# Rework of the preamble: load order, transpose ring depth, PSUM bank assignment for the folded weights, and moving the weight splits to GpSimd

A Trainium2 kernel in raw Bass, reviewed for correctness before it was run.

## The reference

~~~python
import numpy as np
import jax
import jax.numpy as jnp
def _softmax(x, axis=-1):
    return jax.nn.softmax(x, axis=axis)
def _gelu(x):
    return jax.nn.gelu(x, approximate=True)
def _silu(x):
    return jax.nn.silu(x)
def _sigmoid(x):
    return jax.nn.sigmoid(x)
def _layernorm(x, axis=-1, eps=1e-05):
    m = jnp.mean(x, axis=axis, keepdims=True)
    v = jnp.var(x, axis=axis, keepdims=True)
    return (x - m) / jnp.sqrt(v + eps)
def _scatter_add(tgt, idx, src, axis=0):
    return tgt.at[idx].add(src)
def _segment_sum(src, seg, n):
    return jax.ops.segment_sum(src, seg, n)
kernel_name = 'mk_xattn_seq_d1_seqx_r2_f7251e'
def setup_inputs(seed: int=0):
    np.random.seed(seed)
    _w = jnp.asarray
    def _rec_inputs():
        import jax
        import jax.numpy as jnp
        _rk = jax.random.key(seed)
        x = -0.000125 + 0.9999 * jax.random.normal(jax.random.fold_in(_rk, 1), (8, 512, 1024), jnp.float32)
        _lenS = 512 - jax.random.randint(jax.random.fold_in(_rk, 7), (8,), 0, max(1, 512 // 4) + 1, jnp.int32)
        _lenS2 = 512 - jax.random.randint(jax.random.fold_in(_rk, 8), (8,), 0, max(1, 512 // 4) + 1, jnp.int32)
        _ctx_2048P = jax.random.normal(jax.random.fold_in(_rk, 11), (8, 16, 1024), jnp.float32)
        _ctx_2048c = jax.random.dirichlet(jax.random.fold_in(_rk, 511), 0.3 * jnp.ones((16,), jnp.float32), (8, 512))
        _ctx_2048t = jnp.einsum('bsk,bkd->bsd', _ctx_2048c, _ctx_2048P)
        _ctx_2048t = _ctx_2048t * jax.lax.rsqrt(jnp.mean(jnp.square(_ctx_2048t)) + 1e-12) * 0.953939
        ctx_2048 = -1.52775e-05 + 0.999936 * (_ctx_2048t + 0.3 * jax.random.normal(jax.random.fold_in(_rk, 611), (8, 512, 1024), jnp.float32))
        return (x, ctx_2048)
    x, ctx_2048 = _rec_inputs()
    def _L0_xattn_setup():
        import jax, jax.numpy as jnp
        import numpy as np
        B, C, CI, N = (16, 512, 256, 1024)
        EPS = 1e-05
        def _conv1x1(w, b, x):
            return jnp.einsum('oc,bcn->bon', w, x) + b[None, :, None]
        key = jax.random.key(seed)
        ks = jax.random.split(key, 14)
        s = 0.02
        return {'x': jax.random.normal(ks[0], (B, C, N), jnp.float32), 'x_2': jax.random.normal(ks[1], (B, C, N), jnp.float32), 'theta_w': jax.random.normal(ks[2], (CI, C), jnp.float32) * s, 'theta_b': jax.random.normal(ks[3], (CI,), jnp.float32) * s, 'phi_w': jax.random.normal(ks[4], (CI, C), jnp.float32) * s, 'phi_b': jax.random.normal(ks[5], (CI,), jnp.float32) * s, 'g_w': jax.random.normal(ks[6], (CI, C), jnp.float32) * s, 'g_b': jax.random.normal(ks[7], (CI,), jnp.float32) * s, 'w_w': jax.random.normal(ks[8], (C, CI), jnp.float32) * s, 'w_b': jax.random.normal(ks[9], (C,), jnp.float32) * s, 'bn_gamma': jax.random.normal(ks[10], (C,), jnp.float32), 'bn_beta': jax.random.normal(ks[11], (C,), jnp.float32), 'bn_mean': jax.random.normal(ks[12], (C,), jnp.float32), 'bn_var': jax.random.uniform(ks[13], (C,), jnp.float32, 0.5, 1.5)}
    _L0_xattn_all = _L0_xattn_setup()
    _L0_xattn_in = {k: v for k, v in _L0_xattn_all.items() if k in ('theta_w', 'theta_b', 'phi_w', 'phi_b', 'g_w', 'g_b', 'w_w', 'w_b', 'bn_gamma', 'bn_beta', 'bn_mean', 'bn_var')}
    del _L0_xattn_all
    return {'x': x, 'ctx_2048': ctx_2048, 'L0_xattn_theta_w': _L0_xattn_in['theta_w'], 'L0_xattn_theta_b': _L0_xattn_in['theta_b'], 'L0_xattn_phi_w': _L0_xattn_in['phi_w'], 'L0_xattn_phi_b': _L0_xattn_in['phi_b'], 'L0_xattn_g_w': _L0_xattn_in['g_w'], 'L0_xattn_g_b': _L0_xattn_in['g_b'], 'L0_xattn_w_w': _L0_xattn_in['w_w'], 'L0_xattn_w_b': _L0_xattn_in['w_b'], 'L0_xattn_bn_gamma': _L0_xattn_in['bn_gamma'], 'L0_xattn_bn_beta': _L0_xattn_in['bn_beta'], 'L0_xattn_bn_mean': _L0_xattn_in['bn_mean'], 'L0_xattn_bn_var': _L0_xattn_in['bn_var']}
def reference(x, ctx_2048, L0_xattn_theta_w, L0_xattn_theta_b, L0_xattn_phi_w, L0_xattn_phi_b, L0_xattn_g_w, L0_xattn_g_b, L0_xattn_w_w, L0_xattn_w_b, L0_xattn_bn_gamma, L0_xattn_bn_beta, L0_xattn_bn_mean, L0_xattn_bn_var):
    import jax
    import jax.numpy as jnp
    def _L0_xattn_ref(x, x_2, theta_w, theta_b, phi_w, phi_b, g_w, g_b, w_w, w_b, bn_gamma, bn_beta, bn_mean, bn_var):
        import jax, jax.numpy as jnp
        import numpy as np
        B, C, CI, N = (16, 512, 256, 1024)
        EPS = 1e-05
        def _conv1x1(w, b, x):
            return jnp.einsum('oc,bcn->bon', w, x) + b[None, :, None]
        g_x = _conv1x1(g_w, g_b, x_2).transpose(0, 2, 1)
        theta_x = _conv1x1(theta_w, theta_b, x).transpose(0, 2, 1)
        phi_x = _conv1x1(phi_w, phi_b, x_2)
        W = jnp.einsum('bnc,bcm->bnm', theta_x, phi_x) / phi_x.shape[-1]
        y = jnp.einsum('bnm,bmc->bnc', W, g_x).transpose(0, 2, 1)
        wy = _conv1x1(w_w, w_b, y)
        inv_std = jax.lax.rsqrt(bn_var + EPS)
        wy = bn_gamma[None, :, None] * (wy - bn_mean[None, :, None]) * inv_std[None, :, None] + bn_beta[None, :, None]
        return wy + x
    x = _L0_xattn_ref(x, ctx_2048, L0_xattn_theta_w, L0_xattn_theta_b, L0_xattn_phi_w, L0_xattn_phi_b, L0_xattn_g_w, L0_xattn_g_b, L0_xattn_w_w, L0_xattn_w_b, L0_xattn_bn_gamma, L0_xattn_bn_beta, L0_xattn_bn_mean, L0_xattn_bn_var)
    return x
_drawn_inputs = setup_inputs
def setup_inputs(seed=0):
    import zlib
    import numpy as np
    out = dict(_drawn_inputs(seed))
    spreads = {}
    factors = {'L0_xattn_theta_b': 8.0, 'L0_xattn_phi_b': 8.0, 'L0_xattn_g_b': 8.0, 'L0_xattn_w_b': 4.83}
    for name, (base, spread) in spreads.items():
        noise = np.random.default_rng([zlib.crc32(name.encode()), seed]).standard_normal(out[name].shape)
        drawn = base * np.exp(spread * noise) if base else spread * noise
        out[name] = jnp.asarray(drawn.astype(out[name].dtype))
    for name, factor in factors.items():
        out[name] = (out[name] * factor).astype(out[name].dtype)
    return out
~~~

## The kernel before

This version passed the check below.

~~~python
from contextlib import ExitStack
import concourse.bass as bass
from concourse import mybir
P = 128
BANKS = 8
BANK = 512
def xattn(nc, x, ctx_in, theta_wT, phi_wT, g_w, w_wT, columns, rows, out):
    f32 = mybir.dt.float32
    f32r = mybir.dt.float32r
    ALU = mybir.AluOpType
    ACT = mybir.ActivationFunctionType
    B, C, N = x.shape
    CI = theta_wT.shape[1]
    CB, IB, NB = C // P, CI // P, N // P
    NH = N // BANK
    Q = 32
    QUARTERS = P // Q
    NQ = N // QUARTERS
    EPS = 1e-5
    SLOTS = 4
    OUTS = CB * NH
    BW = P + 2
    THETA_B, PHI_B, G_B = 0, IB, 2 * IB
    W_B, MEAN, BETA, GAMMA, VAR = (3 * IB + n * CB for n in range(5))
    COLS = columns.shape[1]
    TASKS = (["S0", "S1", "S2", "S3", "theta0", "mirror0", "mirror1", "theta1"]
             + ["T0", "T1", "T2", "T3", "L0", "L1", "theta2", "theta3"] + [f"out{n}" for n in range(OUTS)])
    PER_BATCH = len(TASKS)
    def done(b, task):
        return PER_BATCH * b + BANKS + TASKS.index(task) + 1
    def half_of(n):
        return n // (2 * NH) * 2 + n % 2, n // 2 % NH
    def reusable(b, task):
        return done(b, task) - BANKS
    S_BLOCKS = [slice(0, 3), slice(1, 4), slice(2, 4), slice(0, 4, 3)]
    WHOLE = [(slice(1, 3), slice(1, 3)), (slice(2, 4), slice(1, 3)), (slice(3, 4), slice(1, 2)), (slice(0, 1), slice(0, 1))]
    MIRRORS = [[(0, 1), (0, 2), (1, 2)], [(1, 3), (2, 3), (3, 0)]]
    V_AFTER = (0, 3, 5, 7)
    with ExitStack() as ctx:
        def sb(name, shape, dt=f32):
            return ctx.enter_context(nc.sbuf_tensor(name, shape, dt))
        def sem(name):
            return ctx.enter_context(nc.semaphore(name))
        Z = sb("Z", [P, C // Q, NQ])
        X = sb("X", [P, CB, N])
        XH, XL = sb("XH", [P, CB, N], f32r), sb("XL", [P, CB, N], f32r)
        ZTH, ZTL = sb("ZTH", [P, NB, CB, BW], f32r), sb("ZTL", [P, NB, CB, BW], f32r)
        ring = sb("ring", [P, 2, C])
        full = sb("full", [P, CB, CB, P])
        SH, SL = sb("SH", [P, CB, CB, P], f32r), sb("SL", [P, CB, CB, P], f32r)
        thH, thL = sb("thH", [P, IB, N], f32r), sb("thL", [P, IB, N], f32r)
        TH, TL = sb("TH", [P, CB, CI], f32r), sb("TL", [P, CB, CI], f32r)
        LH, LL = sb("LH", [P, IB, C], f32r), sb("LL", [P, IB, C], f32r)
        stage = sb("stage", [P, SLOTS, BANK])
        phiT = sb("phiT", [P, CB, CI])
        phiTH, phiTL = sb("phiTH", [P, CB, CI], f32r), sb("phiTL", [P, CB, CI], f32r)
        thetaTH, thetaTL = sb("thetaTH", [P, CB, CI], f32r), sb("thetaTL", [P, CB, CI], f32r)
        VH, VL = sb("VH", [P, CB, C], f32r), sb("VL", [P, CB, C], f32r)
        cols = sb("cols", [P, COLS])
        phi_b_row = sb("phi_b_row", [P, CI])
        h_row = sb("h_row", [P, C])
        ident = sb("ident", [P, P])
        ones = sb("ones", [P, P])
        zsum = sb("zsum", [P, CB])
        phi_sum_parts = sb("phi_sum_parts", [P, CI])
        phi_sum = sb("phi_sum", [P, IB])
        shift = sb("shift", [P, CB])
        scale = sb("scale", [P, CB])
        newton = sb("newton", [P, 3, CB])
        full_rows = full[:, :, :, :].rearrange("p a b c -> p a (b c)")
        T_full = full_rows[:, 0:2, :].rearrange("p a (b i) -> p (a b) i", i=CI)
        L_full = full_rows[:, 2:4, :]
        gw_raw, wwT_raw = stage[:, 0:IB, :], stage[:, IB:2 * IB, :]
        h_parts = full_rows[:, 0:IB, :]
        thetaT_raw = full_rows[:, 2:4, :].rearrange("p a (b i) -> p (a b) i", i=CI)
        bank = [ctx.enter_context(nc.psum_tensor(f"bank{i}", [P, BANK], f32)) for i in range(BANKS)]
        def bank_of(task):
            return bank[TASKS.index(task) % BANKS]
        params_loaded, thetaT_loaded, phiT_loaded = sem("params_loaded"), sem("thetaT_loaded"), sem("phiT_loaded")
        slot_moved = [sem(f"slot_moved{i}") for i in range(SLOTS)]
        z_loaded = [sem(f"z_loaded{a}") for a in range(QUARTERS)]
        x_loaded = [sem(f"x_loaded{j}") for j in range(CB)]
        ident_zeroed, ident_made, ones_made = sem("ident_zeroed"), sem("ident_made"), sem("ones_made")
        var_ready, rooted, chained = sem("var_ready"), sem("rooted"), sem("chained")
        scales_made, h_parts_made = sem("scales_made"), sem("h_parts_made")
        z_half_loaded = [sem(f"z_half_loaded{a}") for a in range(QUARTERS)]
        scaled = sem("scaled")
        v_rounded, w_rounded = sem("v_rounded"), sem("w_rounded")
        theta_w_split, phi_w_split = sem("theta_w_split"), sem("phi_w_split")
        filled, drained = sem("filled"), sem("drained")
        zt_made, zt_rounded, zt_split = sem("zt_made"), sem("zt_rounded"), sem("zt_split")
        x_rounded, x_split = sem("x_rounded"), sem("x_split")
        s_rounded, mirror_rounded, theta_rounded = sem("s_rounded"), sem("mirror_rounded"), sem("theta_rounded")
        parts_step, phi_summed = sem("parts_step"), sem("phi_summed")
        t_rounded, t_split, l_rounded, l_split = sem("t_rounded"), sem("t_split"), sem("l_rounded"), sem("l_split")
        PARTS = ((0, 0), (0, 1), (1, 0))
        ZT, XX, SS, THETA, TT, LX = (ZTH, ZTL), (XH, XL), (SH, SL), (thH, thL), (TH, TL), (LH, LL)
        THETA_W, PHI_W, VV = (thetaTH, thetaTL), (phiTH, phiTL), (VH, VL)
        def ring_blocks(n):
            return ring[:, n % 2, :].rearrange("p (a c) -> p a c", c=P)
        def s_row(t, i):
            return t[:, i, S_BLOCKS[i], :]
        def s_bank(i):
            n = len(range(CB)[S_BLOCKS[i]])
            return bank_of(f"S{i}")[:, 0:n * BW].rearrange("p (a c) -> p a c", c=BW)
        def mirrored(t, n):
            bk = bank_of(f"mirror{n}")[:, 0:3 * P].rearrange("p (a c) -> p a c", c=P)
            if n == 0:
                return (t[:, 1:3, 0, :], bk[:, 0:2, :]), (t[:, 2, 1, :], bk[:, 2, :])
            return (t[:, 3, 1:3, :], bk[:, 0:2, :]), (t[:, 0, 3, :], bk[:, 2, :])
        block = ctx.enter_context(nc.Block())
        @block.sync
        def _(sp):
            def load_z(b):
                for a in range(QUARTERS):
                    sp.dma_start(Z[a * Q:(a + 1) * Q, :, :],
                                 ctx_in[b, :, a * NQ:(a + 1) * NQ].rearrange("(g q) n -> q g n", q=Q)
                                 ).then_inc(z_loaded[a], 16)
            def load_x(b, j):
                sp.dma_start(X[:, j, :], x[b, j * P:(j + 1) * P, :]).then_inc(x_loaded[j], 16)
            def store(b, n):
                j, h = half_of(n)
                sp.dma_start(out[b, j * P:(j + 1) * P, h * BANK:(h + 1) * BANK],
                             stage[:, n % SLOTS, :]).then_inc(slot_moved[n % SLOTS], 16)
            sp.dma_start(cols[:, :], columns).then_inc(params_loaded, 16)
            for m in range(IB):
                sp.dma_start(wwT_raw[:, m, :], w_wT[m * P:(m + 1) * P, :]).then_inc(slot_moved[IB + m], 16)
                sp.dma_start(gw_raw[:, m, :], g_w[m * P:(m + 1) * P, :]).then_inc(slot_moved[m], 16)
            for half, loaded in ((0, z_half_loaded), (1, z_loaded)):
                for a in range(QUARTERS):
                    at = half * NQ // 2
                    sp.dma_start(Z[a * Q:(a + 1) * Q, :, at:at + NQ // 2],
                                 ctx_in[0, :, a * NQ + at:a * NQ + at + NQ // 2].rearrange("(g q) n -> q g n", q=Q)
                                 ).then_inc(loaded[a], 16)
            for j in range(CB):
                load_x(0, j)
            sp.dma_start(thetaT_raw, theta_wT.rearrange("(a p) i -> p a i", p=P)).then_inc(thetaT_loaded, 16)
            sp.dma_start(phiT[:, :, :], phi_wT.rearrange("(a p) i -> p a i", p=P)).then_inc(phiT_loaded, 16)
            sp.dma_start(phi_b_row[:, :], rows.to_broadcast([P, CI])).then_inc(phiT_loaded, 16)
            with sp.Fori(0, B - 1) as b:
                sp.wait_ge(zt_made, NB * b + NB)
                load_z(b + 1)
                for n in range(OUTS):
                    sp.wait_ge(drained, done(b, f"out{n}"))
                    store(b, n)
                    j, h = half_of(n)
                    if h == NH - 1:
                        load_x(b + 1, j)
            for n in range(OUTS):
                sp.wait_ge(drained, done(B - 1, f"out{n}"))
                store(B - 1, n)
            for i in range(SLOTS):
                sp.wait_ge(slot_moved[i], 16 * (1 + B * OUTS // SLOTS))
        @block.gpsimd
        def _(pool):
            nc.gpsimd.memset(ident[:, :], 0.0).then_inc(ident_zeroed, 1)
            nc.gpsimd.memset(ones[:, :], 1.0).then_inc(ones_made, 1)
            pool.wait_ge(ident_zeroed, 1)
            nc.gpsimd.affine_select(out=ident[:, :], in_=ident[:, :], compare_op=ALU.not_equal, fill=1.0, base=0,
                                    pattern=[[-1, P]], channel_multiplier=1).then_inc(ident_made, 1)
        @block.scalar
        def _(act):
            def round_zt(b, n):
                act.wait_ge(zt_made, NB * b + n + 1)
                nc.scalar.copy(ZTH[:, n, :, 0:P], ring_blocks(n)).then_inc(zt_rounded, 1)
            def round_x(b, j):
                act.wait_ge(x_loaded[j], 16 * b + 16)
                nc.scalar.copy(XH[:, j, :], X[:, j, :]).then_inc(x_rounded, 1)
            def round_s(b, i):
                act.wait_ge(filled, done(b, f"S{i}"))
                blocks, at = WHOLE[i]
                nc.scalar.copy(zsum[:, i:i + 1], s_bank(i)[:, 0, P:P + 1])
                nc.scalar.copy(full[:, i, blocks, :], s_bank(i)[:, at, 0:P])
                nc.scalar.copy(s_row(SH, i), s_bank(i)[:, :, 0:P]).then_inc(s_rounded, 1)
            def round_theta(b, n):
                m, h = n % IB, n // IB
                act.wait_ge(filled, done(b, f"theta{n}"))
                nc.scalar.activation(thH[:, m, h * BANK:(h + 1) * BANK], bank_of(f"theta{n}")[:, :],
                                     ACT.Identity, bias=cols[:, THETA_B + m:THETA_B + m + 1]).then_inc(theta_rounded, 1)
            def round_mirror(b, n):
                act.wait_ge(filled, done(b, f"mirror{n}"))
                for place, made in mirrored(SH, n):
                    last = nc.scalar.copy(place, made)
                last.then_inc(mirror_rounded, 1)
            def round_t(b, i):
                act.wait_ge(drained, done(b, f"T{i}"))
                nc.scalar.copy(TH[:, i, :], T_full[:, i, :]).then_inc(t_rounded, 1)
            def round_l(b, m):
                act.wait_ge(drained, done(b, f"L{m}"))
                nc.scalar.copy(LH[:, m, :], L_full[:, m, :]).then_inc(l_rounded, 1)
            def scale_out(b, n):
                j, _ = half_of(n)
                act.wait_ge(filled, done(b, f"out{n}"))
                act.wait_ge(slot_moved[n % SLOTS], 16 * (OUTS // SLOTS) * b + 16 * (n // SLOTS + 1))
                nc.scalar.activation(stage[:, n % SLOTS, :], bank_of(f"out{n}")[:, :], ACT.Identity,
                                     bias=shift[:, j:j + 1], scale=scale[:, j:j + 1]).then_inc(scaled, 1)
            def batch(b, last):
                def round_next_zt(n):
                    if not last:
                        round_zt(b + 1, n)
                round_s(b, 0)
                round_x(b, 0)
                round_x(b, 1)
                round_s(b, 1)
                round_x(b, 2)
                round_x(b, 3)
                round_s(b, 2)
                round_s(b, 3)
                round_next_zt(0)
                round_next_zt(1)
                round_theta(b, 0)
                round_mirror(b, 0)
                round_mirror(b, 1)
                round_theta(b, 1)
                for i in range(CB):
                    round_t(b, i)
                    if i < CB - 1:
                        round_next_zt(2 + i)
                round_next_zt(5)
                round_next_zt(6)
                round_next_zt(7)
                round_l(b, 0)
                round_l(b, 1)
                round_theta(b, 2)
                round_theta(b, 3)
                for n in range(OUTS):
                    scale_out(b, n)
            act.wait_ge(var_ready, 1)
            nc.scalar.activation(newton[:, 1, :], newton[:, 0, :], ACT.Sqrt).then_inc(rooted, 1)
            for n in range(NB):
                round_zt(0, n)
                if n in V_AFTER:
                    i = V_AFTER.index(n)
                    act.wait_ge(filled, i + 1)
                    nc.scalar.copy(VH[:, i, :], bank[i][:, :]).then_inc(v_rounded, 1)
            act.wait_ge(thetaT_loaded, 16)
            nc.scalar.copy(thetaTH[:, :, :], thetaT_raw).then_inc(w_rounded, 1)
            act.wait_ge(phiT_loaded, 32)
            nc.scalar.copy(phiTH[:, :, :], phiT[:, :, :]).then_inc(w_rounded, 1)
            act.wait_ge(theta_w_split, 1)
            act.wait_ge(scales_made, 1)
            with act.Fori(0, B - 1) as b:
                batch(b, False)
            batch(B - 1, True)
        @block.vector
        def _(dve):
            links = [0]
            def link(instruction):
                links[0] += 1
                instruction.then_inc(chained, 1)
                dve.wait_ge(chained, links[0])
            def low(dst, whole, high):
                return nc.vector.tensor_tensor(dst, whole, high.bitcast(f32), ALU.subtract)
            def make_zt(b, n, first=False):
                if not first:
                    dve.wait_ge(zt_split, NB * b + n - 1)
                nc.vector.transpose(ring[:, n % 2, :].rearrange("p (g q) -> p g q", q=Q),
                                    Z[:, :, n * Q:(n + 1) * Q]).then_inc(zt_made, 1)
            def split_zt(b, n):
                dve.wait_ge(zt_rounded, NB * b + n + 1)
                low(ZTL[:, n, :, 0:P], ring_blocks(n), ZTH[:, n, :, 0:P]).then_inc(zt_split, 1)
            def split_x(b, j):
                dve.wait_ge(x_rounded, CB * b + j + 1)
                low(XL[:, j, :], X[:, j, :], XH[:, j, :]).then_inc(x_split, 1)
            def split_s(b, i):
                dve.wait_ge(s_rounded, CB * b + i + 1)
                low(s_row(SL, i), s_bank(i)[:, :, 0:P], s_row(SH, i)).then_inc(drained, 1)
            def sum_phi(b, j):
                if j == 0:
                    nc.vector.tensor_scalar(phi_sum_parts[:, :], phiT[:, 0, :], zsum[:, 0:1], None,
                                            ALU.mult).then_inc(parts_step, 1)
                    return
                dve.wait_ge(parts_step, CB * b + j)
                nc.vector.scalar_tensor_tensor(out=phi_sum_parts[:, :], in0=phiT[:, j, :], scalar=zsum[:, j:j + 1],
                                               in1=phi_sum_parts[:, :], op0=ALU.mult,
                                               op1=ALU.add).then_inc(parts_step, 1)
            def split_theta(b, n):
                m, h = n % IB, n // IB
                part = slice(h * BANK, (h + 1) * BANK)
                dve.wait_ge(theta_rounded, IB * NH * b + n + 1)
                nc.vector.scalar_tensor_tensor(out=thL[:, m, part], in0=bank_of(f"theta{n}")[:, :],
                                               scalar=cols[:, THETA_B + m:THETA_B + m + 1],
                                               in1=thH[:, m, part].bitcast(f32),
                                               op0=ALU.add, op1=ALU.subtract).then_inc(drained, 1)
            def split_mirror(b, n):
                dve.wait_ge(mirror_rounded, 2 * b + n + 1)
                for (place, made), (high, _) in zip(mirrored(SL, n), mirrored(SH, n)):
                    last = low(place, made, high)
                last.then_inc(drained, 1)
            def whole_t(b, i):
                dve.wait_ge(filled, done(b, f"T{i}"))
                if i == CB - 1:
                    nc.vector.scalar_tensor_tensor(out=phi_sum[:, :], in0=cols[:, PHI_B:PHI_B + IB], scalar=float(N),
                                                   in1=bank_of(f"T{i}")[:, CI:CI + IB],
                                                   op0=ALU.mult, op1=ALU.add).then_inc(phi_summed, 1)
                nc.vector.scalar_tensor_tensor(out=T_full[:, i, :], in0=phi_b_row[:, :], scalar=zsum[:, i:i + 1],
                                               in1=bank_of(f"T{i}")[:, 0:CI],
                                               op0=ALU.mult, op1=ALU.add).then_inc(drained, 1)
            def split_t(b, i):
                dve.wait_ge(t_rounded, CB * b + i + 1)
                low(TL[:, i, :], T_full[:, i, :], TH[:, i, :]).then_inc(t_split, 1)
            def whole_l(b, m):
                dve.wait_ge(filled, done(b, f"L{m}"))
                nc.vector.scalar_tensor_tensor(out=L_full[:, m, :], in0=h_row[:, :], scalar=phi_sum[:, m:m + 1],
                                               in1=bank_of(f"L{m}")[:, :],
                                               op0=ALU.mult, op1=ALU.add).then_inc(drained, 1)
            def split_l(b, m):
                dve.wait_ge(l_rounded, IB * b + m + 1)
                low(LL[:, m, :], L_full[:, m, :], LH[:, m, :]).then_inc(l_split, 1)
            def add_up(b, n):
                j, h = half_of(n)
                dve.wait_ge(scaled, OUTS * b + n + 1)
                nc.vector.tensor_tensor(stage[:, n % SLOTS, :], stage[:, n % SLOTS, :],
                                        X[:, j, h * BANK:(h + 1) * BANK], ALU.add).then_inc(drained, 1)
            def batch(b, last):
                def make_next_zt(n):
                    if last:
                        return
                    if n == 0:
                        for a in range(QUARTERS):
                            dve.wait_ge(z_loaded[a], 16 * b + 32)
                    make_zt(b + 1, n)
                def split_next_zt(n):
                    if not last:
                        split_zt(b + 1, n)
                split_s(b, 0)
                sum_phi(b, 0)
                split_x(b, 0)
                split_x(b, 1)
                split_s(b, 1)
                sum_phi(b, 1)
                split_x(b, 2)
                split_x(b, 3)
                split_s(b, 2)
                sum_phi(b, 2)
                split_s(b, 3)
                sum_phi(b, 3)
                make_next_zt(0)
                make_next_zt(1)
                split_theta(b, 0)
                split_mirror(b, 0)
                split_mirror(b, 1)
                split_next_zt(0)
                split_next_zt(1)
                split_theta(b, 1)
                whole_t(b, 0)
                make_next_zt(2)
                split_t(b, 0)
                whole_t(b, 1)
                make_next_zt(3)
                split_t(b, 1)
                whole_t(b, 2)
                split_next_zt(2)
                make_next_zt(4)
                split_t(b, 2)
                whole_t(b, 3)
                split_t(b, 3)
                for n in (5, 6, 7):
                    split_next_zt(n - 2)
                    make_next_zt(n)
                dve.wait_ge(phi_summed, b + 1)
                whole_l(b, 0)
                whole_l(b, 1)
                split_l(b, 0)
                split_l(b, 1)
                split_next_zt(6)
                split_next_zt(7)
                split_theta(b, 2)
                split_theta(b, 3)
                for n in range(OUTS):
                    add_up(b, n)
            def split_v(i):
                dve.wait_ge(v_rounded, i + 1)
                low(VL[:, i, :], bank[i][:, :], VH[:, i, :]).then_inc(drained, 1)
            dve.wait_ge(params_loaded, 16)
            v, root, r = (newton[:, n, :] for n in range(3))
            nc.vector.tensor_scalar(v, cols[:, VAR:VAR + CB], EPS, None, ALU.add).then_inc(var_ready, 1)
            for t, value in ((ZTH, 1.0), (ZTL, 0.0)):
                nc.vector.memset(t[:, :, :, P:BW].bitcast(f32), value)
            dve.wait_ge(rooted, 1)
            link(nc.vector.reciprocal(r, root))
            link(nc.vector.tensor_tensor(root, r, r, ALU.mult))
            link(nc.vector.tensor_tensor(root, root, v, ALU.mult))
            link(nc.vector.tensor_scalar(root, root, -0.5, 1.5, ALU.mult, ALU.add))
            link(nc.vector.tensor_tensor(r, r, root, ALU.mult))
            link(nc.vector.tensor_tensor(r, r, cols[:, GAMMA:GAMMA + CB], ALU.mult))
            link(nc.vector.tensor_tensor(shift[:, :], cols[:, W_B:W_B + CB], cols[:, MEAN:MEAN + CB], ALU.subtract))
            link(nc.vector.tensor_tensor(shift[:, :], shift[:, :], r, ALU.mult))
            link(nc.vector.tensor_tensor(shift[:, :], shift[:, :], cols[:, BETA:BETA + CB], ALU.add))
            nc.vector.tensor_scalar(scale[:, :], r, 1.0 / N, None, ALU.mult).then_inc(scales_made, 1)
            dve.wait_ge(slot_moved[IB], 16)
            link(nc.vector.tensor_scalar(h_parts[:, 0, :], wwT_raw[:, 0, :], cols[:, G_B:G_B + 1], None, ALU.mult))
            dve.wait_ge(slot_moved[IB + 1], 16)
            nc.vector.scalar_tensor_tensor(out=h_parts[:, 1, :], in0=wwT_raw[:, 1, :], scalar=cols[:, G_B + 1:G_B + 2],
                                           in1=h_parts[:, 0, :], op0=ALU.mult, op1=ALU.add).then_inc(h_parts_made, 1)
            for n in range(NB):
                for a in range(QUARTERS):
                    if n == 0:
                        dve.wait_ge(z_half_loaded[a], 16)
                    if n == NB // 2:
                        dve.wait_ge(z_loaded[a], 16)
                make_zt(0, n, first=n < 2)
                if n > 0:
                    split_zt(0, n - 1)
                if n == V_AFTER[0] + 1:
                    split_v(0)
            split_zt(0, NB - 1)
            for i in range(1, CB):
                split_v(i)
            dve.wait_ge(filled, BANKS)
            nc.vector.tensor_copy(h_row[:, :], bank[CB][:, :]).then_inc(drained, BANKS - CB)
            dve.wait_ge(w_rounded, 1)
            low(thetaTL[:, :, :], thetaT_raw, thetaTH[:, :, :]).then_inc(theta_w_split, 1)
            dve.wait_ge(w_rounded, 2)
            low(phiTL[:, :, :], phiT[:, :, :], phiTH[:, :, :]).then_inc(phi_w_split, 1)
            with dve.Fori(0, B - 1) as b:
                batch(b, False)
            batch(B - 1, True)
        @block.tensor
        def _(pe):
            def product(dst, blocks):
                for n, (stationary, moving) in enumerate(blocks):
                    for q, (s, m) in enumerate(PARTS):
                        last = nc.tensor.matmul(dst, stationary(s), moving(m), start=(n == 0 and q == 0),
                                                stop=(n == len(blocks) - 1 and q == len(PARTS) - 1))
                return last
            def gram(b, i):
                pe.wait_ge(drained, reusable(b, f"S{i}"))
                for n in range(NB):
                    if i == 0:
                        pe.wait_ge(zt_split, NB * b + n + 1)
                    for q, (s, m) in enumerate(PARTS):
                        mm = nc.tensor.matmul(s_bank(i), ZT[s][:, n, i, 0:P], ZT[m][:, n, S_BLOCKS[i], :],
                                              start=(n == 0 and q == 0), stop=(n == NB - 1 and q == 2))
                mm.then_inc(filled, 1)
            def theta(b, n):
                m, h = n % IB, n // IB
                pe.wait_ge(drained, reusable(b, f"theta{n}"))
                product(bank_of(f"theta{n}")[:, :],
                        [(lambda s, j=j: THETA_W[s][:, j, m * P:(m + 1) * P],
                          lambda q, j=j: XX[q][:, j, h * BANK:(h + 1) * BANK]) for j in range(CB)]).then_inc(filled, 1)
            def mirror(b, n):
                pe.wait_ge(drained, reusable(b, f"mirror{n}"))
                pe.wait_ge(drained, done(b, f"S{MIRRORS[n][-1][0]}"))
                for q, (i, j) in enumerate(MIRRORS[n]):
                    mm = nc.tensor.transpose(bank_of(f"mirror{n}")[:, q * P:(q + 1) * P],
                                             full[:, i, j, :], ident[:, :])
                mm.then_inc(filled, 1)
            def batch(b):
                for i in range(CB):
                    gram(b, i)
                pe.wait_ge(theta_w_split, 1)
                pe.wait_ge(x_split, CB * b + CB)
                theta(b, 0)
                mirror(b, 0)
                mirror(b, 1)
                theta(b, 1)
                pe.wait_ge(phi_w_split, 1)
                for i in range(CB):
                    if i < 2:
                        pe.wait_ge(drained, done(b, f"mirror{i}"))
                    mm = product(bank_of(f"T{i}")[:, 0:CI],
                                 [(lambda s, j=j: SS[s][:, j, i, :],
                                   lambda q, j=j: PHI_W[q][:, j, :]) for j in range(CB)])
                    if i == CB - 1:
                        pe.wait_ge(parts_step, CB * b + CB)
                        for m in range(IB):
                            mm = nc.tensor.matmul(bank_of(f"T{i}")[:, CI + m:CI + m + 1],
                                                  phi_sum_parts[:, m * P:(m + 1) * P], ones[:, 0:1],
                                                  start=True, stop=True)
                    mm.then_inc(filled, 1)
                pe.wait_ge(drained, reusable(b, "L1"))
                for j in range(CB):
                    pe.wait_ge(t_split, CB * b + j + 1)
                    for m in range(IB):
                        for q, (s, v) in enumerate(PARTS):
                            mm = nc.tensor.matmul(bank_of(f"L{m}")[:, :], TT[s][:, j, m * P:(m + 1) * P],
                                                  VV[v][:, j, :], start=(j == 0 and q == 0), stop=(j == CB - 1 and q == 2))
                        if j == CB - 1:
                            mm.then_inc(filled, 1)
                theta(b, 2)
                theta(b, 3)
                for n in range(OUTS):
                    pe.wait_ge(drained, reusable(b, f"out{n}"))
                    if n == 0:
                        pe.wait_ge(l_split, IB * b + IB)
                    if n == 2:
                        pe.wait_ge(drained, done(b, "theta3"))
                    j, h = half_of(n)
                    product(bank_of(f"out{n}")[:, :],
                            [(lambda s, m=m: LX[s][:, m, j * P:(j + 1) * P],
                              lambda q, m=m: THETA[q][:, m, h * BANK:(h + 1) * BANK]) for m in range(IB)]).then_inc(filled, 1)
            for i in range(CB):
                for m in range(IB):
                    if i == 0:
                        pe.wait_ge(slot_moved[m], 16)
                        pe.wait_ge(slot_moved[IB + m], 16)
                    mm = nc.tensor.matmul(bank[i][:, :], gw_raw[:, m, i * P:(i + 1) * P], wwT_raw[:, m, :],
                                          start=(m == 0), stop=(m == IB - 1))
                mm.then_inc(filled, 1)
            pe.wait_ge(ones_made, 1)
            pe.wait_ge(h_parts_made, 1)
            nc.tensor.matmul(bank[CB][:, :], ones[:, :], h_parts[:, 1, :], start=True, stop=True
                             ).then_inc(filled, BANKS - CB)
            pe.wait_ge(ident_made, 1)
            with pe.Fori(0, B - 1) as b:
                batch(b)
            batch(B - 1)
def kernel(**inputs):
    import numpy as np
    import concourse.bacc as bacc
    from concourse.bass_utils import run_bass_kernel_spmd
    def of(name):
        return np.ascontiguousarray(inputs[name])
    def blocks(name):
        return of(f"L0_xattn_{name}").reshape(-1, P).T
    x = of("x")
    columns = np.concatenate([blocks(n) for n in
                              ("theta_b", "phi_b", "g_b", "w_b", "bn_mean", "bn_beta", "bn_gamma", "bn_var")], axis=1)
    rows = of("L0_xattn_phi_b")[None, :]
    arrays = {
        "x": x,
        "ctx": of("ctx_2048"),
        "theta_wT": np.ascontiguousarray(of("L0_xattn_theta_w").T),
        "phi_wT": np.ascontiguousarray(of("L0_xattn_phi_w").T),
        "g_w": of("L0_xattn_g_w"),
        "w_wT": np.ascontiguousarray(of("L0_xattn_w_w").T),
        "columns": np.ascontiguousarray(columns),
        "rows": np.ascontiguousarray(rows),
    }
    nc = bacc.Bacc("TRN2", target_bir_lowering=False, num_devices=1)
    args = [nc.dram_tensor(f"{name}_dram", a.shape, mybir.dt.from_np(a.dtype), kind="ExternalInput").ap()
            for name, a in arrays.items()]
    args.append(nc.dram_tensor("out_dram", x.shape, mybir.dt.from_np(x.dtype), kind="ExternalOutput").ap())
    xattn(nc, *args)
    r = run_bass_kernel_spmd(nc, [{f"{name}_dram": a for name, a in arrays.items()}], core_ids=[0])
    return r.results[0]["out_dram"]
~~~

## The change

The change shortens the time before the first batch can start. The small weights for V and the first half of the context are loaded first. V is built in banks 4 to 7 with the h row in bank 3, so the S grams can use banks 0 to 3 early, and the low parts of theta and phi are computed on GpSimd instead of the busy Vector engine. The transpose ring grows from two slots to three so that transposes run further ahead of their rounding and splitting.

~~~diff
--- before.py
+++ after.py
@@ -19,8 +19,10 @@
     EPS = 1e-5
     SLOTS = 4
     OUTS = CB * NH
     BW = P + 2
+    RING = 3
+    V_BANK = BANKS - CB
     THETA_B, PHI_B, G_B = 0, IB, 2 * IB
     W_B, MEAN, BETA, GAMMA, VAR = (3 * IB + n * CB for n in range(5))
     COLS = columns.shape[1]
     TASKS = (["S0", "S1", "S2", "S3", "theta0", "mirror0", "mirror1", "theta1"]
@@ -34,9 +36,8 @@
         return done(b, task) - BANKS
     S_BLOCKS = [slice(0, 3), slice(1, 4), slice(2, 4), slice(0, 4, 3)]
     WHOLE = [(slice(1, 3), slice(1, 3)), (slice(2, 4), slice(1, 3)), (slice(3, 4), slice(1, 2)), (slice(0, 1), slice(0, 1))]
     MIRRORS = [[(0, 1), (0, 2), (1, 2)], [(1, 3), (2, 3), (3, 0)]]
-    V_AFTER = (0, 3, 5, 7)
     with ExitStack() as ctx:
         def sb(name, shape, dt=f32):
             return ctx.enter_context(nc.sbuf_tensor(name, shape, dt))
         def sem(name):
@@ -44,9 +45,9 @@
         Z = sb("Z", [P, C // Q, NQ])
         X = sb("X", [P, CB, N])
         XH, XL = sb("XH", [P, CB, N], f32r), sb("XL", [P, CB, N], f32r)
         ZTH, ZTL = sb("ZTH", [P, NB, CB, BW], f32r), sb("ZTL", [P, NB, CB, BW], f32r)
-        ring = sb("ring", [P, 2, C])
+        ring = sb("ring", [P, RING, C])
         full = sb("full", [P, CB, CB, P])
         SH, SL = sb("SH", [P, CB, CB, P], f32r), sb("SL", [P, CB, CB, P], f32r)
         thH, thL = sb("thH", [P, IB, N], f32r), sb("thL", [P, IB, N], f32r)
         TH, TL = sb("TH", [P, CB, CI], f32r), sb("TL", [P, CB, CI], f32r)
@@ -96,9 +97,9 @@
         PARTS = ((0, 0), (0, 1), (1, 0))
         ZT, XX, SS, THETA, TT, LX = (ZTH, ZTL), (XH, XL), (SH, SL), (thH, thL), (TH, TL), (LH, LL)
         THETA_W, PHI_W, VV = (thetaTH, thetaTL), (phiTH, phiTL), (VH, VL)
         def ring_blocks(n):
-            return ring[:, n % 2, :].rearrange("p (a c) -> p a c", c=P)
+            return ring[:, n % RING, :].rearrange("p (a c) -> p a c", c=P)
         def s_row(t, i):
             return t[:, i, S_BLOCKS[i], :]
         def s_bank(i):
             n = len(range(CB)[S_BLOCKS[i]])
@@ -121,23 +122,29 @@
             def store(b, n):
                 j, h = half_of(n)
                 sp.dma_start(out[b, j * P:(j + 1) * P, h * BANK:(h + 1) * BANK],
                              stage[:, n % SLOTS, :]).then_inc(slot_moved[n % SLOTS], 16)
-            sp.dma_start(cols[:, :], columns).then_inc(params_loaded, 16)
-            for m in range(IB):
+            def load_weights_of_v(m):
+                sp.dma_start(gw_raw[:, m, :], g_w[m * P:(m + 1) * P, :]).then_inc(slot_moved[m], 16)
                 sp.dma_start(wwT_raw[:, m, :], w_wT[m * P:(m + 1) * P, :]).then_inc(slot_moved[IB + m], 16)
-                sp.dma_start(gw_raw[:, m, :], g_w[m * P:(m + 1) * P, :]).then_inc(slot_moved[m], 16)
-            for half, loaded in ((0, z_half_loaded), (1, z_loaded)):
+            def load_first_z(half, loaded):
                 for a in range(QUARTERS):
                     at = half * NQ // 2
                     sp.dma_start(Z[a * Q:(a + 1) * Q, :, at:at + NQ // 2],
                                  ctx_in[0, :, a * NQ + at:a * NQ + at + NQ // 2].rearrange("(g q) n -> q g n", q=Q)
                                  ).then_inc(loaded[a], 16)
-            for j in range(CB):
-                load_x(0, j)
+            load_weights_of_v(0)
+            sp.dma_start(cols[:, :], columns).then_inc(params_loaded, 16)
+            load_first_z(0, z_half_loaded)
+            load_weights_of_v(1)
+            load_first_z(1, z_loaded)
             sp.dma_start(thetaT_raw, theta_wT.rearrange("(a p) i -> p a i", p=P)).then_inc(thetaT_loaded, 16)
+            load_x(0, 0)
+            load_x(0, 1)
             sp.dma_start(phiT[:, :, :], phi_wT.rearrange("(a p) i -> p a i", p=P)).then_inc(phiT_loaded, 16)
             sp.dma_start(phi_b_row[:, :], rows.to_broadcast([P, CI])).then_inc(phiT_loaded, 16)
+            load_x(0, 2)
+            load_x(0, 3)
             with sp.Fori(0, B - 1) as b:
                 sp.wait_ge(zt_made, NB * b + NB)
                 load_z(b + 1)
                 for n in range(OUTS):
@@ -157,8 +164,13 @@
             nc.gpsimd.memset(ones[:, :], 1.0).then_inc(ones_made, 1)
             pool.wait_ge(ident_zeroed, 1)
             nc.gpsimd.affine_select(out=ident[:, :], in_=ident[:, :], compare_op=ALU.not_equal, fill=1.0, base=0,
                                     pattern=[[-1, P]], channel_multiplier=1).then_inc(ident_made, 1)
+            for n, (lowest, raw, high, split) in enumerate(((thetaTL, thetaT_raw, thetaTH, theta_w_split),
+                                                            (phiTL, phiT, phiTH, phi_w_split))):
+                pool.wait_ge(w_rounded, n + 1)
+                nc.gpsimd.tensor_tensor(lowest[:, :, :], raw[:, :, :], high[:, :, :].bitcast(f32),
+                                        ALU.subtract).then_inc(split, 1)
         @block.scalar
         def _(act):
             def round_zt(b, n):
                 act.wait_ge(zt_made, NB * b + n + 1)
@@ -228,16 +240,15 @@
             act.wait_ge(var_ready, 1)
             nc.scalar.activation(newton[:, 1, :], newton[:, 0, :], ACT.Sqrt).then_inc(rooted, 1)
             for n in range(NB):
                 round_zt(0, n)
-                if n in V_AFTER:
-                    i = V_AFTER.index(n)
-                    act.wait_ge(filled, i + 1)
-                    nc.scalar.copy(VH[:, i, :], bank[i][:, :]).then_inc(v_rounded, 1)
             act.wait_ge(thetaT_loaded, 16)
             nc.scalar.copy(thetaTH[:, :, :], thetaT_raw).then_inc(w_rounded, 1)
             act.wait_ge(phiT_loaded, 32)
             nc.scalar.copy(phiTH[:, :, :], phiT[:, :, :]).then_inc(w_rounded, 1)
+            for i in range(CB):
+                act.wait_ge(filled, V_BANK + i + 1)
+                nc.scalar.copy(VH[:, i, :], bank[V_BANK + i][:, :]).then_inc(v_rounded, 1)
             act.wait_ge(theta_w_split, 1)
             act.wait_ge(scales_made, 1)
             with act.Fori(0, B - 1) as b:
                 batch(b, False)
@@ -252,10 +263,10 @@
             def low(dst, whole, high):
                 return nc.vector.tensor_tensor(dst, whole, high.bitcast(f32), ALU.subtract)
             def make_zt(b, n, first=False):
                 if not first:
-                    dve.wait_ge(zt_split, NB * b + n - 1)
-                nc.vector.transpose(ring[:, n % 2, :].rearrange("p (g q) -> p g q", q=Q),
+                    dve.wait_ge(zt_split, NB * b + n - RING + 1)
+                nc.vector.transpose(ring[:, n % RING, :].rearrange("p (g q) -> p g q", q=Q),
                                     Z[:, :, n * Q:(n + 1) * Q]).then_inc(zt_made, 1)
             def split_zt(b, n):
                 dve.wait_ge(zt_rounded, NB * b + n + 1)
                 low(ZTL[:, n, :, 0:P], ring_blocks(n), ZTH[:, n, :, 0:P]).then_inc(zt_split, 1)
@@ -368,11 +379,8 @@
                 split_theta(b, 2)
                 split_theta(b, 3)
                 for n in range(OUTS):
                     add_up(b, n)
-            def split_v(i):
-                dve.wait_ge(v_rounded, i + 1)
-                low(VL[:, i, :], bank[i][:, :], VH[:, i, :]).then_inc(drained, 1)
             dve.wait_ge(params_loaded, 16)
             v, root, r = (newton[:, n, :] for n in range(3))
             nc.vector.tensor_scalar(v, cols[:, VAR:VAR + CB], EPS, None, ALU.add).then_inc(var_ready, 1)
             for t, value in ((ZTH, 1.0), (ZTL, 0.0)):
@@ -387,33 +395,33 @@
             link(nc.vector.tensor_tensor(shift[:, :], cols[:, W_B:W_B + CB], cols[:, MEAN:MEAN + CB], ALU.subtract))
             link(nc.vector.tensor_tensor(shift[:, :], shift[:, :], r, ALU.mult))
             link(nc.vector.tensor_tensor(shift[:, :], shift[:, :], cols[:, BETA:BETA + CB], ALU.add))
             nc.vector.tensor_scalar(scale[:, :], r, 1.0 / N, None, ALU.mult).then_inc(scales_made, 1)
-            dve.wait_ge(slot_moved[IB], 16)
-            link(nc.vector.tensor_scalar(h_parts[:, 0, :], wwT_raw[:, 0, :], cols[:, G_B:G_B + 1], None, ALU.mult))
-            dve.wait_ge(slot_moved[IB + 1], 16)
-            nc.vector.scalar_tensor_tensor(out=h_parts[:, 1, :], in0=wwT_raw[:, 1, :], scalar=cols[:, G_B + 1:G_B + 2],
-                                           in1=h_parts[:, 0, :], op0=ALU.mult, op1=ALU.add).then_inc(h_parts_made, 1)
-            for n in range(NB):
-                for a in range(QUARTERS):
-                    if n == 0:
-                        dve.wait_ge(z_half_loaded[a], 16)
-                    if n == NB // 2:
-                        dve.wait_ge(z_loaded[a], 16)
-                make_zt(0, n, first=n < 2)
+            for n in range(NB + 1):
+                if n < NB:
+                    for a in range(QUARTERS):
+                        if n == 0:
+                            dve.wait_ge(z_half_loaded[a], 16)
+                        if n == NB // 2:
+                            dve.wait_ge(z_loaded[a], 16)
+                    make_zt(0, n, first=n < RING)
                 if n > 0:
                     split_zt(0, n - 1)
-                if n == V_AFTER[0] + 1:
-                    split_v(0)
-            split_zt(0, NB - 1)
-            for i in range(1, CB):
-                split_v(i)
-            dve.wait_ge(filled, BANKS)
-            nc.vector.tensor_copy(h_row[:, :], bank[CB][:, :]).then_inc(drained, BANKS - CB)
-            dve.wait_ge(w_rounded, 1)
-            low(thetaTL[:, :, :], thetaT_raw, thetaTH[:, :, :]).then_inc(theta_w_split, 1)
-            dve.wait_ge(w_rounded, 2)
-            low(phiTL[:, :, :], phiT[:, :, :], phiTH[:, :, :]).then_inc(phi_w_split, 1)
+                if n == 1:
+                    dve.wait_ge(slot_moved[IB], 16)
+                    link(nc.vector.tensor_scalar(h_parts[:, 0, :], wwT_raw[:, 0, :], cols[:, G_B:G_B + 1], None,
+                                                 ALU.mult))
+                if n == 2:
+                    dve.wait_ge(slot_moved[IB + 1], 16)
+                    nc.vector.scalar_tensor_tensor(out=h_parts[:, 1, :], in0=wwT_raw[:, 1, :],
+                                                   scalar=cols[:, G_B + 1:G_B + 2], in1=h_parts[:, 0, :],
+                                                   op0=ALU.mult, op1=ALU.add).then_inc(h_parts_made, 1)
+                if n == 4:
+                    dve.wait_ge(filled, V_BANK)
+                    nc.vector.tensor_copy(h_row[:, :], bank[V_BANK - 1][:, :]).then_inc(drained, V_BANK)
+            for i in range(CB):
+                dve.wait_ge(v_rounded, i + 1)
+                low(VL[:, i, :], bank[V_BANK + i][:, :], VH[:, i, :]).then_inc(drained, 1)
             with dve.Fori(0, B - 1) as b:
                 batch(b, False)
             batch(B - 1, True)
         @block.tensor
@@ -489,20 +497,21 @@
                     j, h = half_of(n)
                     product(bank_of(f"out{n}")[:, :],
                             [(lambda s, m=m: LX[s][:, m, j * P:(j + 1) * P],
                               lambda q, m=m: THETA[q][:, m, h * BANK:(h + 1) * BANK]) for m in range(IB)]).then_inc(filled, 1)
-            for i in range(CB):
-                for m in range(IB):
-                    if i == 0:
-                        pe.wait_ge(slot_moved[m], 16)
-                        pe.wait_ge(slot_moved[IB + m], 16)
-                    mm = nc.tensor.matmul(bank[i][:, :], gw_raw[:, m, i * P:(i + 1) * P], wwT_raw[:, m, :],
+            for m in range(IB):
+                pe.wait_ge(slot_moved[m], 16)
+                pe.wait_ge(slot_moved[IB + m], 16)
+                if m == IB - 1:
+                    pe.wait_ge(ones_made, 1)
+                    pe.wait_ge(h_parts_made, 1)
+                    nc.tensor.matmul(bank[V_BANK - 1][:, :], ones[:, :], h_parts[:, 1, :], start=True, stop=True
+                                     ).then_inc(filled, V_BANK)
+                for i in range(CB):
+                    mm = nc.tensor.matmul(bank[V_BANK + i][:, :], gw_raw[:, m, i * P:(i + 1) * P], wwT_raw[:, m, :],
                                           start=(m == 0), stop=(m == IB - 1))
-                mm.then_inc(filled, 1)
-            pe.wait_ge(ones_made, 1)
-            pe.wait_ge(h_parts_made, 1)
-            nc.tensor.matmul(bank[CB][:, :], ones[:, :], h_parts[:, 1, :], start=True, stop=True
-                             ).then_inc(filled, BANKS - CB)
+                    if m == IB - 1:
+                        mm.then_inc(filled, 1)
             pe.wait_ge(ident_made, 1)
             with pe.Fori(0, B - 1) as b:
                 batch(b)
             batch(B - 1)
~~~

## The check

The check is the build for the chip, then a run in the instruction-level simulator with its race detector on. The run must end, and the outputs must be finite and agree with the reference within bounds. The ways it can end:

A. it passes
B. a data race: two accesses to the same memory (SBUF, PSUM or DRAM) that nothing orders, a PSUM bank conflict among them
C. a semaphore race: a wait that different increments can meet, or an increment or clear that is not ordered with a wait and can change what the wait sees
D. deadlock or hang: instructions wait on each other for ever, whether the build finds the cycle, the simulator stops, or the run times out
E. NaN or inf turns up in an output or on the way
F. wrong values: finite, but they differ from the reference by more than the check allows
G. a read of memory that was never written or still holds another tile's data, or an access out of bounds
H. the build refuses the kernel: no space, an operand or instruction that the hardware rules do not allow, or a check of the builder such as low-precision accumulation
I. the chip stops the program with an error

## The review, before the run

**SBUF space.** `RING = 3` adds 2048 bytes per partition.
- The large tensors through `VL` sum to 207,360 bytes and the rest bring the total to 212,688.
- The Trainium skill's SBUF page leaves about 208 KiB (212,992 bytes) after the descriptor scratch.
- Padding each small tensor to 32 bytes gives 212,800, so it fits with under 200 bytes to spare. A coarser pad of 128 bytes, or a larger hidden reservation, would refuse the build.

**Ring reuse.** Slot `n % RING` was last used by `n - 3` in the same batch. `zt_split >= NB*b + n - RING + 1` covers that split for n = 3..7.
- Eight is not a multiple of three. At n = 0 of the next batch, slot 0 was last used by n = 6, while the wait only proves splits up to n = 5. At n = 1, slot 1 was last used by n = 7.
- Another chain closes this. `make_next_zt(0)` follows `split_s(b, 0)`, which waits on `s_rounded`. ACT gets there after `filled` S0, and PE's `gram(b, 0)` waits for `zt_split` up to `NB * b + 8`. All eight splits, and the ACT reads before them, are therefore complete.
- The batch order also has no stall: make 3 needs split 0, make 4 needs split 1, and makes 5 to 7 need splits 2 to 4. Each is issued earlier.

**PSUM banks and counts.** The h matmul adds 4 to `filled`, then the four V groups take it to 8.
- On the drain side, the `h_row` copy adds 4 to `drained` and the V splits take it to 8.
- `reusable` for S0..S3 is 1..4. Banks 0 to 2 are untouched before then, and bank 3 is drained at 4.
- theta0, mirror0, mirror1 and theta1 need 5..8, which match banks 4..7.
- ACT reads bank 4+i before `v_rounded` and DVE reads it afterwards, so the two do not collide. The interleaved V accumulations sit in separate banks, so no `start` clears another group.

**Waits removed from DVE.** DVE no longer waits on `w_rounded`, which used to prove that `phiT` and `phi_b_row` had landed.
- It now waits on `v_rounded`. ACT issues those copies after `act.wait_ge(phiT_loaded, 32)`, so `sum_phi` and `whole_t` remain ordered after the loads.

**Aliases in `full` and `stage`.**
- `thetaT_raw` (rows 2 and 3) is read by ACT and Pool. `act.wait_ge(theta_w_split, 1)` stands before the first `round_s`, so the overwrite waits for Pool.
- `theta_w_split` is no longer raised by DVE. The `h_parts` rows stay safe because `round_s` waits for `filled` 9, past the h matmul and hence past `h_parts_made`.
- `gw_raw` and `wwT_raw` are read by PE and DVE before `filled` reaches 8, long before `scale_out` writes `stage`.

**Pool splits.** `w_rounded` counts 1 and 2 come from ACT in order, and each split semaphore has one increment. PE waits for both before using the weights. `thetaTH` and `phiTH` reach PE through Pool. Neither instruction touches PSUM, and both are elementwise on the same partitions. The remaining doubt is whether a float32r output is accepted on GpSimd; earlier code used it only on ACT and DVE.

**Deadlock.** SP issues all first loads without a wait. PE's h matmul needs `h_parts_made`, issued by DVE at n = 2, which needs `round_zt(0, 0)` and `round_zt(0, 1)`. DVE's `filled >= 4` at n = 4 follows. ACT's V copies need loads, PE and DVE's transposes, and Pool needs only ACT. There is no cycle.

**Other checks.**
- `link` still counts in program order.
- `z_half_loaded` covers n = 0..3 and `z_loaded` covers 4..7.
- Each `x_loaded[j]` has its own semaphore, so reordering the loads is harmless.
- V and h operands are unchanged, so the numerics are unchanged.
- VH and VL are complete at `drained` 8, before the L products.

The least trusted place is the build: `RING = 3` with almost no SBUF left, then the float32r output of `nc.gpsimd.tensor_tensor`.

A 81%, B 4%, C 1%, D 2%, E 1%, F 1%, G 1%, H 8%, I 1%

Forecast: A

## The result

The version passed the check.

## Which parts matter

Each of these was run through the same check:

- the change without its part at lines 125 to 140 (from `sp.dma_start(cols[:, :], columns).then_inc(params_loaded, 16)`) of the kernel before: passed the check

## Why

**Ring of three slots.** Slot `n % RING` is used every third trip, and within a batch `dve.wait_ge(zt_split, NB * b + n - RING + 1)` covers the split of trip n - 3.

Eight trips do not divide by three, so the batch boundary needs more. For trip 0 of batch b+1 the wait proves the splits of batch b only up to trip 5, while slot 0 was last held by trip 6. For trip 1 it proves up to trip 6, while slot 1 was last held by trip 7.

The order comes from elsewhere. `make_next_zt(0)` stands after `split_s(b, 0)`, which waits for `s_rounded`. ACT raises that only after `filled` for S0. PE raises that only after `pe.wait_ge(zt_split, NB * b + n + 1)` for all eight trips. Hoisting `make_next_zt(0)` above the `split_s` calls would have taken that chain away. ACT's reads of the slot would still be covered, since DVE waits for `zt_rounded` in each `split_zt` earlier in its own stream; at the first batch boundary, DVE's own last read of the slot and its new write would be ordered by program order alone (not run).

**Bank 3 and the `filled` count.** DVE reads bank 3 after `dve.wait_ge(filled, V_BANK)`. PE issues the h matmul, worth 4, before any V group signals, so a count of 4 can only mean h. ACT's waits for `V_BANK + i + 1` are then 5 to 8 and match the V groups in order. With the h matmul after the V groups, the fourth V group would have met DVE's wait and bank 3 could have been read before h was written there (not run).

**The `drained` count.** `h_row` adds 4 and the V splits bring it to 8. `reusable` gives 1 to 4 for S0 to S3 and 5 to 8 for theta0, mirror0, mirror1 and theta1. Banks 0 to 2 are not written in the preamble, bank 3 is free at 4, and banks 4 to 7 are freed one by one at 5 to 8.

**Interleaved V groups.** Four accumulations stay open while the h matmul runs with `start=True`. Each has its own bank. The Trainium skill's PSUM page says a first matmul clears the written-bits of its own bank only, so no partial sum is lost.

**Splits on GpSimd.** ACT rounds, `w_rounded` reaches 1 and then 2, and Pool subtracts. PE waits on `theta_w_split` and `phi_w_split`. `thetaT_raw` shares rows 2 and 3 of `full`, and `act.wait_ge(theta_w_split, 1)` stands before ACT's first write there. The pass shows that the builder takes the float32r output on this engine.

**`phiT` on DVE.** DVE lost its wait on `w_rounded`. It still waits for `v_rounded` and, in each batch, `s_rounded`. ACT raises both after `act.wait_ge(phiT_loaded, 32)`.

**Space.** The tensors add up to 212,688 bytes per partition, against about 208 KiB. A fourth ring slot would add 2048 bytes and pass that figure (not run).

**Load order.** Leaving out the new order of loads also passed. Each load is awaited on its own semaphore or on the full count, so correctness does not rest on that order.

The evidence does not settle which of the other parts is needed for the pass, nor whether any of them saves time.

## On a chip

The pass does not show how the chip itself rounds the float32r output of `nc.gpsimd.tensor_tensor`; nothing shown settles that. The Trainium skill's SBUF page says Vector instructions with two SBUF inputs contend with GpSimd instructions that read SBUF, so the moved splits may block or be blocked there, which bears on time only.

## The review in hindsight

The review forecast A and was right. The step that decided it was the ring. It noticed "Eight is not a multiple of three", found that the wait at the batch boundary is too weak by itself, and went on to the chain through `split_s`, `s_rounded`, `filled` and `gram`. Stopping at the weak wait could have led to letter B.

The bank counts were worked with numbers and agree with the code. The 8% on H rested on the SBUF margin and on the float32r output on GpSimd. The build accepted both.

One point was narrower than it could be. For `phiT` it named only `v_rounded` as the new order. `s_rounded`, which DVE awaits before each `sum_phi`, gives the same guarantee, so that place is safer than the review suggests.

## What to carry to other kernels

When a ring's depth changes, check the reuse distance across the outer loop as well as inside it: if the trip count is not a multiple of the depth, a wait computed from the trip number can point at the wrong earlier user, and some other chain must close the gap. When banks are reassigned under one counting semaphore, recount each wait against the producers in issue order, so that each value can only mean the intended one. When work moves to another engine, list every access that the old engine's wait used to protect and find what orders it now.
